# A change to a kernel

A Trainium2 kernel in raw Bass. Each change is traced through the code before it is run; then its result is given, and at the end why.

## The inputs

The reference program's inputs, by name, type and shape:

~~~text
x: float32 [8, 128, 256]
ctx_2048: float32 [8, 128, 256]
g_xattn: float32 [2]
g_ffn: float32 [2]
L0_xattn_ssm_kernel: float32 [16, 256]
L0_xattn_D: float32 [16]
L0_ffn_base_W: float32 [256, 256]
L0_ffn_router_W: float32 [32, 256]
L0_ffn_A: float32 [64, 256]
L0_ffn_B: float32 [256, 64]
L0_ffn_biases: float32 [64]
L1_xattn_wq: float32 [256, 256]
L1_xattn_bq: float32 [256]
L1_xattn_wkv: float32 [512, 256]
L1_xattn_bkv: float32 [512]
L1_xattn_wp: float32 [256, 256]
L1_xattn_bp: float32 [256]
L1_ffn_gate: float32 [8, 256]
L1_ffn_expert_bias: float32 [8]
L1_ffn_w1: float32 [8, 128, 256]
L1_ffn_w2: float32 [8, 256, 128]
L1_ffn_w3: float32 [8, 128, 256]
L1_ffn_shared_w1: float32 [128, 256]
L1_ffn_shared_w2: float32 [256, 128]
L1_ffn_shared_w3: float32 [128, 256]
~~~

## The kernel

This version passes the check below. Parts that the changes do not touch are left out, as marked.

~~~python
from contextlib import ExitStack
import concourse.bass as bass
from concourse import mybir
F32 = mybir.dt.float32
BF16 = mybir.dt.bfloat16
ALU = mybir.AluOpType
ACT = mybir.ActivationFunctionType
AX = mybir.AxisListType
P = 128
VW = 32
NB = 8
DM = 256
NH0, HD0 = 16, 8
NL = DM // P
NH1, HD1 = 16, 16
NR, RP, TOPK = 64, 2, 8
NE, HID = 8, 128
GT = 4
NG = NB // GT
EPS = 1e-5
QMAX = 127.0
SMIN = 1e-8
LORA = TOPK * 16.0 / TOPK
ROUND = 1.5 * 2.0 ** 23
GONE = -3.0e38
# ... lines 26 to 31 stand in the diff
EB_AT = BP_AT + DM
G_AT = EB_AT + NE
ROWS = G_AT + 4
class Steps:
    def __init__(self, eng, sem):
        self.eng, self.sem, self.n = eng, sem, 0
    def mark(self, ins):
        ins.then_inc(self.sem, 1)
        self.n += 1
    def wait(self):
        self.eng.wait_ge(self.sem, self.n)
def build(nc, x, ctxr, kern, consts, rows, cols, wff, bt, wkv, wqp, gate, w1, w3, w2, sw1, sw3, sw2, out):
    with ExitStack() as ctx:
        def sb(name, shape, dt=F32):
            return ctx.enter_context(nc.sbuf_tensor(name, shape, dt))
        def sem(name):
            return ctx.enter_context(nc.semaphore(name))
        PS = ctx.enter_context(nc.psum_tensor("PS", [P, 8, 512], F32))
        X = sb("X", [P, NB, DM])
        CT = sb("CT", [P, NL, NB, P])
        T_R = sb("T_R", [P, NH0 * 2 * P])
        R1 = sb("R1", [P, 12560])
        R2 = sb("R2", [P, 16384])
# ... lines 55 to 64 left out
        IDB = sb("IDB", [P, P], BF16)
# ... lines 66 to 71 left out
        RS = sb("RS", [P, NB])
# ... lines 73 to 80 left out
        I = CON[:, 0:P]
# ... lines 82 to 86 left out
        def carve(region, at=0):
            at = [at]
            def take(n, dt=F32):
                a = at[0]
                words = n if dt is F32 else n // 2
                at[0] += words
                v = region[:, a:a + words]
                return v if dt is F32 else v.bitcast(dt)
            return take
        t = carve(T_R)
# ... lines 97 to 109 left out
        t = carve(R1)
        KT = t(NB * 2 * P).rearrange("p (c b m) -> p c b m", b=NB, c=2)
        V = t(NB * NH1 * VW).rearrange("p (b h d) -> p b h d", b=NB, h=NH1)
        W1 = t(NL * NE * HID, BF16).rearrange("p (k e n) -> p k e n", k=NL, e=NE)
        W3 = t(NL * NE * HID, BF16).rearrange("p (k e n) -> p k e n", k=NL, e=NE)
        W2 = t(NE * DM, BF16).rearrange("p (e n) -> p e n", e=NE)
        SW1 = t(NL * HID).rearrange("p (k n) -> p k n", k=NL)
        SW3 = t(NL * HID).rearrange("p (k n) -> p k n", k=NL)
        SW2 = t(DM)
        GW = t(NL * NE).rearrange("p (k n) -> p k n", k=NL)
        HST = t(512)
        XPB = t(NB * DM).rearrange("p (b d) -> p b d", b=NB)
        Z0 = XPB
        t = carve(R3)
        WQI = t(4 * DM, BF16).rearrange("p (w k n) -> p w k n", w=2, k=NL)
        WQT = t(4 * DM).rearrange("p (a n) -> p a n", a=4)
        WQB = t(4 * DM, BF16).rearrange("p (a n) -> p a n", a=4)
        DG = t(2 * P).rearrange("p (a n) -> p a n", a=2)
        t = carve(R2)
        AZ = t(2 * DM).rearrange("p (a d) -> p a d", a=2)
        AT_ = t(2 * DM).rearrange("p (a d) -> p a d", a=2)
        AQ = t(2 * DM, BF16).rearrange("p (a d) -> p a d", a=2)
        AQT = t(2 * DM, BF16).rearrange("p (a k n) -> p a k n", a=2, k=NL)
        AQH = t(2 * DM).rearrange("p (a c n) -> p a c n", a=2, c=2)
        O = t(2 * DM).rearrange("p (a d) -> p a d", a=2)
        OT_ = t(2 * DM).rearrange("p (a d) -> p a d", a=2)
        OQ = t(2 * DM, BF16).rearrange("p (a d) -> p a d", a=2)
        OQT = t(2 * DM, BF16).rearrange("p (a k n) -> p a k n", a=2, k=NL)
        KBD = t(2 * 4 * P).rearrange("p (a c s m) -> p a c s m", a=2, c=2, s=2)
# ... lines 139 to 151 stand in the diff
        HT = t(2 * 512, BF16).rearrange("p (a n) -> p a n", a=2)
        AM, AS, AR = SM[:, 0:8], SM[:, 8:16], SM[:, 16:24]
        OM, OS, OR = SM[:, 24:32], SM[:, 32:40], SM[:, 40:48]
        MX1 = SM[:, 48:48 + 32].rearrange("p (a k) -> p a k", a=2)
        RO = SM[:, 80:80 + 32].rearrange("p (a k) -> p a k", a=2)
        take = carve(SM, 112)
        GE, GE1, GS, GM = (take(GT * NE).rearrange("p (b n) -> p b n", b=GT) for _ in range(4))
        GR, GL = (take(GT * NS).rearrange("p (b n) -> p b n", b=GT) for _ in range(2))
        GG = take(NB * NE).rearrange("p (b n) -> p b n", b=NB)
        L = {n: sem("ld_" + n) for n in ("x0", "x1", "kern", "lag", "g", "ctx", "k0", "k1", "k2", "k3", "con", "row", "col", "wff", "bt", "wkv",
                                         "wqp", "gate", "w1", "w3", "w2", "sw1", "sw3", "sw2")}
        ln0 = sem("ln0")
        gates = sem("gates")
        tanh = sem("tanh")
        rstd0 = sem("rstd0")
        z0 = sem("z0")
        nmr = sem("nmr")
        qtr = sem("qtr")
        qt = sem("qt")
        lag0 = sem("lag0")
        toep = sem("toep")
        wcast = sem("wcast")
# ... lines 174 to 220 left out
        a_s, a_mx, a_sub, a_et, a_ex, a_pv = (sem(n) for n in (
            "a_s",
            "a_mx",
            "a_sub",
            "a_et",
            "a_ex",
            "a_pv"))
        o_pe, o_nt = sem("o_pe"), sem("o_nt")
        o_n, o_q, o_tr, o_ev, o_mm, o_y, x3 = (sem(n) for n in (
            "o_n",
            "o_q",
            "o_tr",
            "o_ev",
            "o_mm",
            "o_y",
            "x3"))
        o_sc = sem("o_sc")
        y_d, x3_d = sem("y_d"), sem("x3_d")
        m_ln, m_rs, m_z, m_tr, m_zt, m_gl, m_ge, m_gt = (sem(n) for n in (
            "m_ln",
            "m_rs",
            "m_z",
            "m_tr",
            "m_zt",
# ... lines 245 to 259 stand in the diff
        FOLD0 = 2
        FRT = 8
        AZT = 5
        ONT = 6
        LATE = 3
        MGT = 2 * GT + 4
        block = ctx.enter_context(nc.Block())
        AB = NL * NB
        CTH = CT[:, :, :, :].rearrange("p a b n -> p (a b) n")
        QTH = QT[:, :, :, :].rearrange("p a b n -> p (a b) n")
        def dve_has(h):
            return h % 4 == 0
        def upper(eng, h):
            k = CTH[:, :, HD0 * h:HD0 * h + HD0]
            return eng.tensor_tensor(KV[:, h % RING, :, 0:32].rearrange("p c (i j) -> p c i j", i=4),
                                     k[:, :, 0:4].unsqueeze(3).to_broadcast([P, AB, 4, 8]),
                                     k.unsqueeze(2).to_broadcast([P, AB, 4, 8]), ALU.mult)
        def lower(eng, h):
            k = CTH[:, :, HD0 * h + 4:HD0 * h + 8]
            return eng.tensor_tensor(KV[:, h % RING, :, 32:48].rearrange("p c (i j) -> p c i j", i=4),
                                     k.unsqueeze(3).to_broadcast([P, AB, 4, 4]),
                                     k.unsqueeze(2).to_broadcast([P, AB, 4, 4]), ALU.mult)
        def f_bank(b):
            return 5 if b == NB - 1 else 2 + b % 2
        def a_bank(b):
            return 4 if b < 2 else 6
        def o_bank(b):
            return 6 if b < NB - LATE else (b - NB + LATE) % 2
        def acc(g, j):
            return PS[:, ((0, 1), (6, 0))[g][j // 2], DM * (j % 2):DM * (j % 2) + DM]
        GE_AT = 3
        TC = [0, 2, 4, 10, NH0]
        PLAIN = 2
        UNITS = NG * (NE + 1)
        HALF = DM
        def gates_done(g):
# ... lines 296 to 301 stand in the diff
                lo, hi = TC[n], TC[n + 1]
                sp.dma_start(T[:, lo:hi, :], bass.AP(src.tensor, lo * 384, [[1, P], [384, hi - lo], [1, 2 * P]])
                             ).then_inc(L["k%d" % n], 16)
            def rows_in(n):
                sp.dma_start(X[:, GT * n:GT * n + GT, :], x[:, GT * n:GT * n + GT, :]).then_inc(L["x%d" % n], 16)
            rows_in(0)
            sp.dma_start(CT[:, :, :, :], ctxr).then_inc(L["ctx"], 16)
            rows_in(1)
            lags(0, kern)
            sp.dma_start(WKV[:, :, :], wkv).then_inc(L["wkv"], 16)
            sp.wait_ge(L["lag"], 16)
            lags(1, lagged)
            lags(2, lagged)
            lags(3, lagged)
            sp.dma_start(WFF[:, :, :], wff).then_inc(L["wff"], 16)
            sp.dma_start(BT[:, :], bt).then_inc(L["bt"], 16)
            sp.dma_start(WST[:, 0, :].rearrange("p (k e n) -> p k e n", k=NL, e=NE), w1).then_inc(L["w1"], 16)
            sp.dma_start(WST[:, 1, :].rearrange("p (k e n) -> p k e n", k=NL, e=NE), w3).then_inc(L["w3"], 16)
            sp.wait_ge(wcast, 1)
            sp.dma_start(WST[:, 0, :].rearrange("p (e n) -> p e n", e=NE), w2).then_inc(L["w2"], 16)
# ... lines 322 to 330 stand in the diff
            nc.gpsimd.memset(ONES[:, :], 1.0).then_inc(ones_s, 1)
            nc.gpsimd.memset(EPSC[:, :], EPS).then_inc(ones_s, 1)
            nc.gpsimd.memset(GL[:, :, :], FULL).then_inc(ones_s, 1)
            pool.wait_ge(L["kern"], 16)
            nc.gpsimd.tensor_tensor(KP[:, P - 1:P], KP[:, P - 1:P], KP[:, 383:384], ALU.add).then_inc(lag0, 1)
            pool.wait_ge(L["ctx"], 16)
            for h in range(NH0):
                if not dve_has(h):
                    if h >= RING:
                        pool.wait_ge(conv, h - RING + 1)
                    if h == 3:
                        pool.wait_ge(nmr, 2)
                    upper(nc.gpsimd, h).then_inc(kv_p, 1)
                    lower(nc.gpsimd, h).then_inc(kv_p, 1)
            pool.wait_ge(conv, NH0)
            nc.gpsimd.memset(V[:, :, :, 16:17], 1.0).then_inc(v_ones, 1)
            nc.gpsimd.memset(V[:, :, :, 17:VW], 0.0).then_inc(v_ones, 1)
            def bias_values(b):
                pool.wait_ge(vev, b + 1)
                v = V[:, b, :, 0:HD1]
                nc.gpsimd.tensor_tensor(v, v, ROW[:, BV_AT:BV_AT + DM].rearrange("p (h d) -> p h d", h=NH1), ALU.add
                                        ).then_inc(v_b, 1)
            def block_keys(b):
                if b == 0:
                    pool.wait_ge(kev, 2)
                if b == GT:
                    pool.wait_ge(kev, 2 * NG)
                if b == 2:
                    pool.wait_ge(a_s0, 2)
                elif b > 2:
                    pool.wait_ge(a_s, b - 2)
                for c in range(2):
                    nc.gpsimd.tensor_tensor(KBD[:, b % 2, c], KT[:, c, b, :].unsqueeze(1).to_broadcast([P, 2, P]),
                                            MASK.unsqueeze(2).to_broadcast([P, 2, P]), ALU.mult).then_inc(kbd, 1)
            def bias_rows(b):
                pool.wait_ge(x2, b + 1)
                nc.gpsimd.tensor_tensor(XPB[:, b, :], X[:, b, :], BPG[:, :], ALU.add).then_inc(xpb, 1)
            def finish(b):
                pool.wait_ge(o_y, b + 1)
                nc.gpsimd.tensor_tensor(Y[:, b % 2, :], Y[:, b % 2, :], SWPB[:, :], ALU.mult).then_inc(o_sc, 1)
                pool.wait_ge(o_sc, b + 1)
                nc.gpsimd.tensor_tensor(X[:, b, :], Y[:, b % 2, :], XPB[:, b, :], ALU.add).then_inc(x3, 1)
# ... lines 373 to 383 stand in the diff
                pair = PR[:, :, :, :, :].rearrange("p (a b) i h j -> p b a (i h j)", a=NL)[:, b]
                nc.gpsimd.tensor_tensor(pair[:, :, 0:512], pair[:, :, 0:512], pair[:, :, 512:1024], ALU.add
                                        ).then_inc(fold, 1)
            fold_sums(FOLD0)
            bias_values(0)
            fold_sums(FOLD0 + 1)
            for b in range(1, NB - 2):
                bias_values(b)
                if b + FOLD0 + 1 < NB:
                    fold_sums(b + FOLD0 + 1)
            pool.wait_ge(prep, PREP)
            pool.wait_ge(isum, NB)
            block_keys(0)
            bias_values(NB - 2)
            bias_values(NB - 1)
            block_keys(1)
            for b in range(NB - 2):
                bias_rows(b)
            pool.wait_ge(v_dg, 3)
            for b in range(2, NB):
                block_keys(b)
                if b < 4:
# ... lines 406 to 412 left out
            for u in range(2, NG * NE):
                expert_rows(u)
        @block.scalar
        def _(act):
# ... lines 417 to 423 left out
            def rstd(sem_in, count, lo, hi, done, base):
# ... lines 425 to 428 left out
                nc.scalar.activation(RS[:, lo:hi], LNV[:, lo:hi], ACT.Exp, scale=-0.5).then_inc(done, 1)
            for n in range(2):
                rstd(ln0, NB * (n + 1), GT * n, GT * n + GT, rstd0, 2 * n)
                if n == 1:
                    act.wait_ge(L["row"], 16)
                    nc.scalar.activation(TG[:, :], ROW[:, G_AT:G_AT + 4], ACT.Exp, scale=2.0).then_inc(gates, 1)
                act.wait_ge(nmr, n + 1)
                for b in range(GT * n, GT * n + GT):
                    nc.scalar.activation(Z0[:, b, :], X[:, b, :], ACT.Identity, bias=NMR[:, b:b + 1],
                                         scale=RS[:, b:b + 1]).then_inc(z0, 1)
# ... lines 439 to 445 left out
            for c in range(4):
                act.wait_ge(prep, 3 + 3 * (c + 1))
                nc.scalar.activation(WQB[:, c, :], WQT[:, c, :], ACT.Copy, bias=-ROUND).then_inc(wq_b, 1)
# ... lines 449 to 451 left out
            def keys_out(u):
                g, c = divmod(u, 2)
                act.wait_ge(ktr, u + 1)
                nc.scalar.activation(KT[:, c, GT * g:GT * g + GT, :],
                                     PS[:, 4, :].rearrange("p (b m) -> p b m", b=GT),
# ... lines 457 to 470 left out
            def f_exp(b):
                act.wait_ge(f_mm, b + 1)
                nc.scalar.activation(FE[:, b % 2, :], PS[:, 6 + b % 2, 0:32], ACT.Exp, scale=-1.0
                                     ).then_inc(f_ex, 1)
            def f_mev(b):
                act.wait_ge(f_mt, b + 1)
                nc.scalar.activation(FMT[0:NR, b % 2, :], PS[0:NR, f_bank(b), 0:P], ACT.Copy, scale=LORA
# ... lines 478 to 480 left out
            def a_zq_(b):
                act.wait_ge(a_z, AZT * (b + 1))
                nc.scalar.activation(AQ[:, b % 2, :], AT_[:, b % 2, :], ACT.Copy, bias=-ROUND).then_inc(a_zq, 1)
# ... lines 484 to 488 left out
            def a_q0_(b):
                act.wait_ge(a_mm, b + 1)
                nc.scalar.activation(Q0[:, b % 2, :], PS[:, a_bank(b), P:P + DM], ACT.Copy, scale=AS[:, b:b + 1]
                                     ).then_inc(a_q0, 1)
            def a_q_(b):
                act.wait_ge(a_qt, b + 1)
                for c in range(2):
                    nc.scalar.activation(AQH[:, b % 2, c, :], PS[:, a_bank(b), P * c:P * c + P], ACT.Identity,
                                         bias=COL[:, c:c + 1], scale=WS[:, c:c + 1]).then_inc(a_q, 1)
            def a_exp(b, k):
                act.wait_ge(a_et, 4 * b + k + 1)
# ... lines 500 to 505 left out
            def o_q_(b):
                act.wait_ge(o_n, ONT * (b + 1))
                nc.scalar.activation(OQ[:, b % 2, :], OT_[:, b % 2, :], ACT.Copy, bias=-ROUND).then_inc(o_q, 1)
            def o_y_(b):
# ... lines 510 to 514 left out
                nc.scalar.activation(Y[:, b % 2, :], PS[:, o_bank(b), P:P + DM], ACT.Copy, scale=OS[:, b:b + 1]
# ... lines 516 to 523 left out
            def m_zt_(b):
                act.wait_ge(m_tr, b + 1)
                nc.scalar.copy(MZT[:, b // GT, :, P * (b % GT):P * (b % GT) + P],
                               PS[:, 6, 0:DM].rearrange("p (k n) -> p k n", k=NL)).then_inc(m_zt, 1)
            def m_ge_(g):
                act.wait_ge(m_gl, g + 1)
                if g >= 1:
                    act.wait_ge(m_gt, gates_done(g - 1))
                logits = PS[:, 6, 0:GT * NE].rearrange("p (b n) -> p b n", b=GT)
                if g == 0:
                    nc.scalar.activation(GE[:, :, :], logits, ACT.Exp, scale=-1.0).then_inc(m_ge, 1)
                else:
                    nc.scalar.activation(GE[:, :, :], logits, ACT.Tanh, scale=0.5).then_inc(m_ge, 1)
# ... lines 537 to 571 left out
                if s + 2 < NB:
                    a_q0_(s + 2)
                if s >= 1:
                    a_exp(s - 1, 1)
                if s + 2 < NB:
                    a_q_(s + 2)
                if 1 <= s < NB - 3:
                    a_rstd(s + 3)
                if s >= 1:
                    a_exp(s - 1, 2)
                    a_exp(s - 1, 3)
                if s >= 3:
                    o_ev_(s - 3)
                if s + 3 < NB:
                    a_zq_(s + 3)
                if s >= 3:
                    o_y_(s - 3)
                if s >= 1:
                    o_pe_(s - 1)
                if s >= 5:
                    m_zt_(s - 5)
            def last_rows(u):
# ... lines 594 to 602 stand in the diff
                if v >= 2:
                    act.wait_ge(e_ht, v - 1)
                nc.scalar.activation(HS[:, v % 2, :], PS[:, 2 + 2 * (v % 2), :], ACT.Silu).then_inc(e_si, 1)
            a_exp(NB - 1, 0)
            o_q_(NB - 3)
            a_exp(NB - 1, 1)
            m_rstd(NB - 5)
            a_exp(NB - 1, 2)
            o_ev_(NB - 3)
            a_exp(NB - 1, 3)
            m_zt_(NB - 5)
            o_y_(NB - 3)
            o_pe_(NB - 1)
            o_q_(NB - 2)
            m_rstd(NB - 4)
            o_ev_(NB - 2)
            m_ge_(0)
            o_y_(NB - 2)
            m_zt_(NB - 4)
            o_q_(NB - 1)
            m_rstd(NB - 3)
# ... lines 624 to 642 stand in the diff
            for n in range(2):
                at = slice(HALF * n, HALF * n + HALF)
                nc.scalar.activation(HS[:, v % 2, at], PS[:, 2 + 2 * (v % 2), at], ACT.Silu).then_inc(last_si, 1)
        @block.vector
        def _(dve):
            V_ = nc.vector
            st = Steps(dve, ln0)
            def head_products(h):
                if h >= RING:
                    dve.wait_ge(conv, h - RING + 1)
                upper(V_, h).then_inc(kv_d, 1)
                lower(V_, h).then_inc(kv_d, 1)
            def toeplitz(h):
                if h in TC:
                    dve.wait_ge(L["k%d" % TC.index(h)], 16)
                V_.scalar_tensor_tensor(T[:, h, 0:P], J, ROW[:, D_AT + h:D_AT + h + 1], T[:, h, 0:P],
                                        ALU.mult, ALU.add).then_inc(toep, 1)
            def q_out(b):
                dve.wait_ge(qtr, b + 1)
                V_.tensor_scalar(QT[:, :, b, :], PS[:, 4 + b % 4, 0:DM].rearrange("p (a n) -> p a n", a=NL),
                                 TG[:, 0:1], None, ALU.mult).then_inc(qt, 1)
            def units_of(h):
# ... lines 665 to 667 left out
                at = 2 * (h % 3)
                C = PS[:, at:at + 2, :].rearrange("p a (b c) -> p (a b) c", b=NB)
# ... lines 670 to 672 left out
                V_.tensor_tensor(PR[:, :, 0:4, h, :], CU, q[:, :, 0:4].unsqueeze(3).to_broadcast([P, AB, 4, 8]),
                                 ALU.mult).then_inc(prod, 1)
                V_.tensor_tensor(PR[:, :, 4:8, h, 0:4], CU[:, :, :, 4:8].rearrange("p c j i -> p c i j"), q1, ALU.mult
                                 ).then_inc(prod, 1)
                V_.tensor_tensor(PR[:, :, 4:8, h, 4:8], C[:, :, 32:48].rearrange("p c (i j) -> p c i j", i=4), q1,
                                 ALU.mult).then_inc(prod, 1)
            def stats(n):
                dve.wait_ge(L["x%d" % n], 16)
                for b in range(GT * n, GT * n + GT):
                    st.mark(V_.bn_stats(ST6[:, b, :], X[:, b, :]))
                st.wait()
                for b in range(GT * n, GT * n + GT):
                    st.mark(V_.bn_aggr(MV[:, b, :], ST6[:, b, :]))
            def shifts(n):
                dve.wait_ge(rstd0, 2 * n + 2)
                half = slice(GT * n, GT * n + GT)
                V_.scalar_tensor_tensor(NMR[:, half], MV[:, half, 0:1].rearrange("p a b -> p (a b)"), -1.0,
                                        RS[:, half], ALU.mult, ALU.mult).then_inc(nmr, 1)
# ... lines 691 to 706 left out
            s_tg.mark(V_.tensor_scalar(TG[:, :], TG[:, :], -2.0, 1.0, ALU.mult, ALU.add))
# ... lines 708 to 713 left out
            def scales(c):
                pr.wait()
                pr.mark(V_.tensor_scalar(WS[:, c:c + 1], WR[:, c:c + 1], 1.0 / QMAX, SMIN, ALU.mult, ALU.max))
# ... lines 717 to 719 left out
                pr.mark(V_.tensor_scalar(WQT[:, c, :], WQP[:, c, :], WR[:, c:c + 1], ROUND, ALU.mult, ALU.add))
            for h in range(NH0):
# ... lines 722 to 724 left out
                if h == 5:
                    pr.mark(V_.tensor_copy(IDB[:, :], I))
                    pr.mark(V_.tensor_scalar(BPG[:, :], ROW[:, BP_AT:BP_AT + DM], TG[:, 1:2], None, ALU.mult))
# ... lines 728 to 732 left out
                if h == 12:
                    assert pr.n == PREP
                    for c in range(2):
                        st_dg.mark(V_.tensor_scalar(DG[:, c, :], I, WS[:, 2 + c:3 + c], None, ALU.mult))
            dve.wait_ge(swp, 1)
            st_dg.mark(V_.tensor_scalar(SWPB[:, :], PS[:, 7, 0:DM], TG[:, 1:2], None, ALU.mult))
# ... lines 739 to 749 left out
            def f_rows(b):
# ... lines 751 to 753 left out
                V_.tensor_scalar(FZ[:, b % 2, :], X[:, b, :], MV[:, b, 0:1], RS[:, b:b + 1], ALU.subtract, ALU.mult
                                 ).then_inc(f_z, 1)
            def f_route(b, k):
# ... lines 757 to 771 left out
                elif k == 5:
                    s.mark(V_.scalar_tensor_tensor(FSP[:, a, :], FR[:, a, :], GONE, FL[:, a, :], ALU.is_equal,
                                                   ALU.mult, accum_out=FSUM[:, a:a + 1]))
                elif k == 6:
                    s.mark(V_.reciprocal(FRS[:, a:a + 1], FSUM[:, a:a + 1]))
                else:
                    s.mark(V_.scalar_tensor_tensor(FMG[:, a, :], PS[:, 6 + a, 32:96], FRS[:, a:a + 1],
                                                   FSP[:, a, :], ALU.mult, ALU.mult))
            def f_out(b):
                dve.wait_ge(f_lo, b + 1)
                V_.scalar_tensor_tensor(X[:, b, :], PS[:, 6 + b % 2, 96:352], TG[:, 2:3], X[:, b, :], ALU.mult,
                                        ALU.add).then_inc(x2, 1)
            s_al, s_az, s_on = Steps(dve, a_ln), Steps(dve, a_z), Steps(dve, o_n)
# ... lines 785 to 791 left out
            def a_quant(b, k):
                a, s = b % 2, s_az
                s.wait()
                if k == 0:
                    dve.wait_ge(a_rs, 2 * (b + 1))
                    s.mark(V_.tensor_scalar(AZ[:, a, :], X[:, b, :], MV[:, b, 0:1], RS[:, b:b + 1],
                                            ALU.subtract, ALU.mult))
                elif k == 1:
                    s.mark(V_.tensor_reduce(AM[:, b:b + 1], AZ[:, a, :], AX.X, ALU.max, apply_absolute_value=True))
                elif k == 2:
                    s.mark(V_.tensor_scalar(AS[:, b:b + 1], AM[:, b:b + 1], 1.0 / QMAX, SMIN, ALU.mult, ALU.max))
                elif k == 3:
                    s.mark(V_.reciprocal(AR[:, b:b + 1], AS[:, b:b + 1]))
                else:
                    if b >= 2:
                        dve.wait_ge(a_zq, b - 1)
                    s.mark(V_.tensor_scalar(AT_[:, a, :], AZ[:, a, :], AR[:, b:b + 1], ROUND, ALU.mult, ALU.add))
# ... lines 809 to 816 left out
            def a_subtract(b, c):
                a, ks = b % 2, slice(8 * c, 8 * c + 8)
                dve.wait_ge(a_mx, 2 * b + c + 1)
                if b >= 2:
                    dve.wait_ge(a_et, 4 * (b - 2) + 2 * c + 2)
                V_.tensor_tensor(SS[:, a, ks, :], S4[:, ks, :], MX1[:, a, ks].unsqueeze(2).to_broadcast([P, 8, P]),
                                 ALU.subtract).then_inc(a_sub, 1)
            def o_norm(b, k):
# ... lines 825 to 830 left out
                elif k == 1:
                    s.mark(V_.tensor_tensor(O[:, a, :].rearrange("p (h d) -> p h d", h=NH1), o[:, :, 0:16],
                                            RO[:, a, :].unsqueeze(2).to_broadcast([P, NH1, HD1]), ALU.mult))
                elif k == 2:
                    s.mark(V_.tensor_reduce(OM[:, b:b + 1], O[:, a, :], AX.X, ALU.max, apply_absolute_value=True))
                elif k == 3:
                    s.mark(V_.tensor_scalar(OS[:, b:b + 1], OM[:, b:b + 1], 1.0 / QMAX, SMIN, ALU.mult, ALU.max))
                elif k == 4:
                    s.mark(V_.reciprocal(OR[:, b:b + 1], OS[:, b:b + 1]))
                else:
                    if b >= 2:
                        dve.wait_ge(o_q, b - 1)
                    s.mark(V_.tensor_scalar(OT_[:, a, :], O[:, a, :], OR[:, b:b + 1], ROUND, ALU.mult, ALU.add))
            s_ml, s_mg = Steps(dve, m_ln), Steps(dve, m_gt)
# ... lines 845 to 854 left out
            def m_rows(b):
                dve.wait_ge(m_rs, 2 * (b + 1))
                V_.tensor_scalar(MX[:, b, :], X[:, b, :], MV[:, b, 0:1], RS[:, b:b + 1], ALU.subtract, ALU.mult
                                 ).then_inc(m_z, 1)
            def m_gates(g, k):
                s = s_mg
                s.wait()
                if k == 0 and g == 1:
                    dve.wait_ge(m_ge, g + 1)
                    s.mark(V_.tensor_scalar(GS[:, :, :], GE[:, :, :], 0.5, 0.5, ALU.mult, ALU.add))
# ... lines 865 to 871 left out
                elif k == 2:
                    s.mark(V_.tensor_tensor(GL[:, :, 0:NE], GS[:, :, :],
                                            ROW[:, EB_AT:EB_AT + NE].unsqueeze(1).to_broadcast([P, GT, NE]), ALU.add))
                elif k == 3:
                    for j in range(GT):
                        s.mark(V_.max(GM[:, j, :], GL[:, j, :]))
                elif k == 4:
                    for j in range(GT):
                        s.mark(V_.match_replace(GR[:, j, :], GM[:, j, :], GL[:, j, :], GONE))
                else:
                    s.mark(V_.scalar_tensor_tensor(GG[:, GT * g:GT * g + GT, :], GR[:, :, 0:NE], GONE, GS[:, :, :],
                                                   ALU.is_equal, ALU.mult))
# ... lines 884 to 948 left out
                    o_norm(s - 2, 3)
                if new:
                    a_quant(s + 3, 0)
                if norm:
                    o_norm(s - 2, 4)
                if new:
                    a_quant(s + 3, 1)
                if norm:
                    o_norm(s - 2, 5)
                if new:
                    a_quant(s + 3, 2)
                if moe:
                    m_stats(s - 4, 0)
                if new:
                    a_quant(s + 3, 3)
                if moe:
                    m_stats(s - 4, 1)
                if new:
                    a_quant(s + 3, 4)
            def finish(b):
                dve.wait_ge(o_y, b + 1)
                V_.tensor_tensor(Y[:, b % 2, :], Y[:, b % 2, :], SWPB[:, :], ALU.mult).then_inc(y_d, 1)
# ... lines 971 to 980 stand in the diff
            o_norm(NB - 2, 1)
            m_stats(NB - 4, 0)
            o_norm(NB - 2, 2)
            m_stats(NB - 4, 1)
            for k in range(3, 6):
                o_norm(NB - 2, k)
            finish(NB - 3)
            o_norm(NB - 1, 0)
            m_rows(NB - 4)
            o_norm(NB - 1, 1)
            m_stats(NB - 3, 0)
            o_norm(NB - 1, 2)
            m_stats(NB - 3, 1)
            for k in range(3, 6):
                o_norm(NB - 1, k)
            finish(NB - 2)
            m_stats(NB - 2, 0)
            m_gates(0, 0)
            m_gates(0, 1)
            m_stats(NB - 2, 1)
            m_gates(0, 2)
            m_gates(0, 3)
# ... lines 1003 to 1018 stand in the diff
                    for n in range(2):
                        at = slice(HALF * n, HALF * n + HALF)
                        dve.wait_ge(last_si, n + 1)
                        V_.tensor_tensor(HT[:, v % 2, at], HS[:, v % 2, at], PS[:, 3 + 2 * (v % 2), at], ALU.mult
                                         ).then_inc(last_ht, 1)
                    for j in range(GT):
                        b = GT * g + j
                        dve.wait_ge(last_acc, j // 2 + 1)
                        V_.scalar_tensor_tensor(X[:, b, :], acc(g, j), TG[:, 3:4], X[:, b, :], ALU.mult, ALU.add
                                                ).then_inc(x4, 1)
                    break
                dve.wait_ge(e_si, v + 1)
                if v >= 2:
                    dve.wait_ge(e_acc, v - 1)
                dst = HT[:, v % 2, :] if e >= 1 else HST
                V_.tensor_tensor(dst, HS[:, v % 2, :], PS[:, 3 + 2 * (v % 2), :], ALU.mult).then_inc(e_ht, 1)
# ... lines 1035 to 1040 stand in the diff
                    for j in range(GT):
                        b = GT * g + j
                        V_.scalar_tensor_tensor(X[:, b, :], acc(g, j),
                                                TG[:, 3:4], X[:, b, :], ALU.mult, ALU.add).then_inc(x4, 1)
        @block.tensor
        def _(pe):
            M = nc.tensor.matmul
            TR = nc.tensor.transpose
            def q_transposes(bs):
                for b in bs:
                    pe.wait_ge(z0, b + 1)
                    if b >= 4:
                        pe.wait_ge(qt, b - 3)
                    for a in range(NL):
                        ins = TR(PS[:, 4 + b % 4, P * a:P * a + P], Z0[:, b, P * a:P * a + P], I)
                    ins.then_inc(qtr, 1)
            def convolve(h):
                if h < PLAIN:
                    pe.wait_ge(toep, h + 1)
                elif h in TC:
                    pe.wait_ge(L["k%d" % TC.index(h)], 16)
                if dve_has(h):
                    pe.wait_ge(kv_d, 2 * (h // 4 + 1))
# ... lines 1064 to 1070 left out
                at = 2 * (h % 3)
                one, two = (PS[:, k, :].rearrange("p (b c) -> p b c", b=NB)[:, :, 0:48] for k in (at, at + 1))
# ... lines 1073 to 1076 left out
            q_transposes(range(GT))
            convolve(0)
            q_transposes(range(GT, NB))
# ... lines 1080 to 1082 left out
            def keys(u, k):
                g, c = divmod(u, 2)
# ... lines 1085 to 1089 left out
                ins = M(PS[:, 4, :], WKV[:, k, P * c:P * c + P],
                        CT[:, k, GT * g:GT * g + GT, :], start=(k == 0), stop=(k == NL - 1))
# ... lines 1092 to 1102 left out
            for w in range(2):
                for k in range(NL):
                    for c in range(2):
                        at = ((w * NL + k) * 2 + c) * 64
                        ins = TR(PS[:, 6, at:at + 64].bitcast(BF16), WQB[:, 2 * w + c, P * k:P * k + P], IDB[:, :])
# ... lines 1108 to 1127 left out
            def f_transpose(b):
# ... lines 1129 to 1133 left out
                for k in range(NL):
                    ins = TR(PS[:, f_bank(b), P * k:P * k + P], FZ[:, b % 2, P * k:P * k + P], I)
# ... lines 1136 to 1148 left out
            def f_mid_t(b):
                pe.wait_ge(f_rt, FRT * (b + 1))
                TR(PS[0:NR, f_bank(b), 0:P], FMG[:, b % 2, :], I).then_inc(f_mt, 1)
# ... lines 1152 to 1157 left out
            def chain_free(s):
# ... lines 1159 to 1168 left out
                else:
                    pe.wait_ge(kev, 2 * NG)
            def a_transpose(b):
                pe.wait_ge(a_zq, b + 1)
                chain_free(b - 2)
                for k in range(NL):
                    at = 64 * k
                    ins = TR(PS[:, a_bank(b), at:at + 64].bitcast(BF16), AQ[:, b % 2, P * k:P * k + P], IDB[:, :])
# ... lines 1177 to 1183 left out
            def a_q_transpose(b):
                pe.wait_ge(a_q0, b + 1)
                for c in range(2):
                    ins = TR(PS[:, a_bank(b), P * c:P * c + P], Q0[:, b % 2, P * c:P * c + P], I)
# ... lines 1188 to 1210 left out
            def a_turn(b, k):
# ... lines 1212 to 1216 left out
                for h in range(4):
                    ins = TR(PS[:, 4 + k % 2, P * h:P * h + P], SS[:, b % 2, 4 * k + h, :], I)
                ins.then_inc(a_et, 1)
            def place(h):
                return 4 * (h % 8 // 2) + 2 * (h // 8) + h % 2
            def a_values(b, k):
                if b >= 1 and k == 0:
                    pe.wait_ge(o_n, ONT * (b - 1) + 2)
# ... lines 1225 to 1233 left out
            def o_rows(b):
                pe.wait_ge(o_pe, b + 1)
                for k in range(4):
                    ins = TR(PS[:, 7, P * k:P * k + P], OTS[:, b % 2, P * k:P * k + P], I)
                ins.then_inc(o_nt, 1)
            def o_transpose(b):
# ... lines 1240 to 1248 left out
                for k in range(NL):
                    at = 64 * k
                    ins = TR(PS[:, o_bank(b), at:at + 64].bitcast(BF16), OQ[:, b % 2, P * k:P * k + P], IDB[:, :])
# ... lines 1252 to 1290 left out
            def m_transpose(b):
# ... lines 1292 to 1294 left out
                elif b == GT:
# ... lines 1296 to 1298 left out
                for k in range(NL):
                    ins = TR(PS[:, 6, P * k:P * k + P], MX[:, b, P * k:P * k + P], I)
                ins.then_inc(m_tr, 1)
            def m_logits(g):
                if g == 0:
                    pe.wait_ge(L["gate"], 16)
                pe.wait_ge(m_zt, GT * (g + 1))
                for j in range(GT):
                    for k in range(NL):
                        ins = M(PS[:, 6, NE * j:NE * j + NE], MZT[:, g, k, P * j:P * j + P], GW[:, k, :],
                                start=(k == 0), stop=(k == NL - 1))
                ins.then_inc(m_gl, 1)
            for s in range(NB):
# ... lines 1312 to 1315 left out
                if s >= 2:
                    o_rows(s - 2)
                if s + 2 < NB:
                    a_project(s + 2)
                if s >= 1:
                    a_turn(s - 1, 1)
                if s + 2 < NB:
                    a_q_transpose(s + 2)
                if s >= 1:
                    a_turn(s - 1, 2)
                    a_turn(s - 1, 3)
                if s + 1 < NB:
                    a_scores(s + 1)
                if s >= 3:
                    o_transpose(s - 3)
                if s >= 1:
                    a_values(s - 1, 0)
                    a_values(s - 1, 2)
                if s >= 3:
                    o_project(s - 3)
                if s >= 1:
                    a_values(s - 1, 1)
# ... lines 1338 to 1359 stand in the diff
                    pe.wait_ge(a_sub, 2 * NB)
                elif n == 0:
                    pe.wait_ge(a_ex, 4 * NB)
# ... lines 1363 to 1369 stand in the diff
                g, e = divmod(v, NE + 1)
                if v < UNITS - 1:
                    pe.wait_ge(e_ht, v + 1)
                if v == 0:
                    pe.wait_ge(o_y, NB)
                elif e == 0:
                    pe.wait_ge(m_ge, NG)
                for j in range(GT):
                    if e == 0 and g == 1 and j == 2:
                        pe.wait_ge(x4, 2)
                    if v == UNITS - 1 and j % 2 == 0:
                        pe.wait_ge(last_ht, j // 2 + 1)
                    src = HT[:, v % 2, :] if e >= 1 else HST
                    ins = M(acc(g, j), src[:, P * j:P * j + P],
                            W2[:, e - 1, :] if e >= 1 else SW2, start=(e == 0 and j % 2 == 0),
                            stop=(e == NE), skip_group_check=True)
                    if v == UNITS - 1 and j % 2 == 1:
                        ins.then_inc(last_acc, 1)
                if v < UNITS - 1:
                    ins.then_inc(e_acc, 1)
            pe.wait_ge(wcast, 3)
            for name in ("sw1", "sw3", "sw2"):
                pe.wait_ge(L[name], 16)
            a_turn(NB - 1, 0)
            a_turn(NB - 1, 1)
            o_rows(NB - 2)
            o_transpose(NB - 3)
            a_turn(NB - 1, 2)
            m_transpose(NB - 5)
            a_turn(NB - 1, 3)
            o_project(NB - 3)
            for k in (0, 2, 1, 3):
                a_values(NB - 1, k)
            o_transpose(NB - 2)
            o_rows(NB - 1)
            m_logits(0)
            o_project(NB - 2)
            m_transpose(NB - 4)
            e_hidden(0, 0)
            o_transpose(NB - 1)
# ... lines 1410 to 1424 stand in the diff
                e_out(v - 1)
                if v == GE_AT - 1:
                    m_logits(1)
_OUT = ((8, 128, 256), "float32")
def kernel(**inputs):
    import numpy as np
    import concourse.bacc as bacc
    from concourse.bass_utils import run_bass_kernel_spmd
    def chunks(w):
        return np.ascontiguousarray(w.reshape(-1, P, w.shape[-1]).transpose(1, 0, 2))
    i = {k: np.asarray(v) for k, v in inputs.items()}
    kp = np.zeros((NH0, 384), np.float32)
    kp[:, P - 1:P - 1 + DM] = i["L0_xattn_ssm_kernel"]
    kp[:, 383] = i["L0_xattn_D"]
    eye = np.eye(P, dtype=np.float32)
    mask = np.where(np.arange(P)[:, None] // HD1 % 2 == np.arange(2)[None], HD1 ** -0.5, 0.0)
    consts = np.concatenate([eye, eye[::-1], mask], 1)
    row = np.concatenate([i["L0_xattn_D"], i["L0_ffn_biases"], i["L1_xattn_bkv"][DM:], i["L1_xattn_bp"],
                          i["L1_ffn_expert_bias"], i["g_xattn"], i["g_ffn"]])[None]
    col = np.concatenate([i["L1_xattn_bq"].reshape(2, P).T, i["L1_xattn_bkv"][:DM].reshape(2, P).T], 1)
    a = {
        "x": i["x"].transpose(1, 0, 2),
# ... lines 1447 to 1456 left out
        "w1": i["L1_ffn_w1"].transpose(2, 0, 1).reshape(NL, P, NE, HID).transpose(1, 0, 2, 3),
        "w3": i["L1_ffn_w3"].transpose(2, 0, 1).reshape(NL, P, NE, HID).transpose(1, 0, 2, 3),
# ... lines 1459 to 1470 left out
~~~

## The check

Each version is built for the chip and then run in the instruction-level simulator with its race detector on. The run must end, and the outputs must be finite and agree with the reference within bounds. A version can fail by a data race, a semaphore race, a deadlock, NaN or inf, wrong values, a read of memory that it has not written, or a refusal by the build. The simulator fills memory that was never written with NaN and refuses most reads of bytes that still belong to an earlier tile.

## Change 1, to the kernel above

~~~diff
--- before.py
+++ after.py
@@ -26,6 +26,7 @@
 FULL = 3.0e38
 NS = 14
 RING = 6
+XS = 4
 D_AT, BIAS_AT = 0, NH0
 BV_AT = BIAS_AT + NR
 BP_AT = BV_AT + DM
@@ -139,13 +140,15 @@
         SS = t(2 * 16 * P).rearrange("p (a k m) -> p a k m", a=2, k=16)
         ET = t(2 * 16 * P).rearrange("p (a k n) -> p a k n", a=2, k=16)
         t = carve(T_R)
-        XB = t(2 * GT * DM, BF16).rearrange("p (a b d) -> p a b d", a=2, b=GT)
-        XBT = t(2 * NL * 512, BF16).rearrange("p (a k n) -> p a k n", a=2, k=NL)
+        t(2048)
         Q0 = t(2 * DM).rearrange("p (a d) -> p a d", a=2)
         Y = t(2 * DM).rearrange("p (a d) -> p a d", a=2)
         OTS = t(2 * 512).rearrange("p (a n) -> p a n", a=2)
         t = carve(R2)
         MX = QT[:, :, :, :].rearrange("p a b n -> p (a b n)").rearrange("p (b d) -> p b d", b=NB)
+        s_at = carve(SS[:, :, :, :].rearrange("p a k m -> p (a k m)"))
+        XB = s_at(XS * GT * DM, BF16).rearrange("p (a b d) -> p a b d", a=XS, b=GT)
+        XBT = s_at(XS * NL * 512, BF16).rearrange("p (a j k n) -> p a j k n", a=XS, j=GT, k=NL)
         t2 = carve(CT[:, :, :, :].rearrange("p a b n -> p (a b n)"))
         MZT = t2(NG * NL * 512).rearrange("p (g k n) -> p g k n", g=NG, k=NL)
         HS = t(2 * 512).rearrange("p (a n) -> p a n", a=2)
@@ -245,15 +248,14 @@
             "m_gl",
             "m_ge",
             "m_gt"))
-        e_xb, e_tr, e_td, e_h, e_si, e_ht, e_acc = (sem(n) for n in (
+        e_xb, e_h, e_si, e_ht, e_acc = (sem(n) for n in (
             "e_xb",
-            "e_tr",
-            "e_td",
             "e_h",
             "e_si",
             "e_ht",
             "e_acc"))
-        e_xa = sem("e_xa")
+        e_xa, e_xd = sem("e_xa"), sem("e_xd")
+        e_td = [sem("e_td%d" % n) for n in range(XS)]
         x4, stored = sem("x4"), sem("stored")
         last_si, last_ht, last_acc = sem("last_si"), sem("last_ht"), sem("last_acc")
         PREP = 15
@@ -296,6 +298,8 @@
             return MGT * (g + 1) - g
         def expert(v):
             return v - v // (NE + 1) - 1
+        def unit(u):
+            return u + 1 + u // NE
         @block.sync
         def _(sp):
             def lags(n, src):
@@ -322,9 +326,23 @@
             for name, dst, src in (("gate", GW, gate), ("sw1", SW1, sw1), ("sw3", SW3, sw3)):
                 sp.dma_start(dst, src).then_inc(L[name], 16)
             sp.dma_start(SW2, sw2).then_inc(L["sw2"], 16)
-            for b in range(NB):
+            def store(b):
                 sp.wait_ge(x4, b + 1)
                 sp.dma_start(out[b], X[:, b, :]).then_inc(stored, 16)
+            for u in range(NG * NE):
+                if u == 0:
+                    sp.wait_ge(a_et, 4 * NB)
+                sp.wait_ge(e_xb, 2 * (u + 1))
+                sp.wait_ge(e_xa, u + 1)
+                sp.wait_ge(e_xd, u + 1)
+                if u >= XS:
+                    sp.wait_ge(e_h, 2 * (unit(u - XS) + 1))
+                sp.dma_start(XBT[:, u % XS].rearrange("p j k n -> p (j k) n"),
+                             XB[:, u % XS].rearrange("p j d -> p (j d)"), transpose=True).then_inc(e_td[u % XS], 16)
+                if u >= NG * NE - GT:
+                    store(u - (NG * NE - GT))
+            for b in range(GT, NB):
+                store(b)
             sp.wait_ge(stored, 16 * NB)
         @block.gpsimd
         def _(pool):
@@ -373,11 +391,13 @@
             def expert_rows(u):
                 g, e = divmod(u, NE)
                 pool.wait_ge(m_gt, gates_done(g))
-                if u >= 2:
-                    pool.wait_ge(e_tr, u - 1)
-                for j in range(GT - 1):
+                if u == 0:
+                    pool.wait_ge(a_et, 4 * NB)
+                if u >= XS:
+                    pool.wait_ge(e_td[u % XS], 16 * (u // XS))
+                for j in range(2):
                     b = GT * g + j
-                    nc.gpsimd.tensor_scalar(XB[:, u % 2, j, :], MX[:, b, :], GG[:, b, e:e + 1], 1.0,
+                    nc.gpsimd.tensor_scalar(XB[:, u % XS, j, :], MX[:, b, :], GG[:, b, e:e + 1], 1.0,
                                             ALU.mult, ALU.mult).then_inc(e_xb, 1)
             def fold_sums(b):
                 pool.wait_ge(prod, 3 * NH0)
@@ -594,9 +614,11 @@
                 g, e = divmod(u, NE)
                 b = GT * g + GT - 1
                 act.wait_ge(m_gt, gates_done(g))
-                if u >= 2:
-                    act.wait_ge(e_tr, u - 1)
-                nc.scalar.activation(XB[:, u % 2, GT - 1, :], MX[:, b, :], ACT.Copy, scale=GG[:, b, e:e + 1]
+                if u == 0:
+                    act.wait_ge(a_et, 4 * NB)
+                if u >= XS:
+                    act.wait_ge(e_td[u % XS], 16 * (u // XS))
+                nc.scalar.activation(XB[:, u % XS, GT - 1, :], MX[:, b, :], ACT.Copy, scale=GG[:, b, e:e + 1]
                                      ).then_inc(e_xa, 1)
             def silu(v):
                 act.wait_ge(e_h, 2 * v + 1)
@@ -624,19 +646,21 @@
             o_ev_(NB - 1)
             o_y_(NB - 1)
             last_rows(0)
+            last_rows(1)
             m_zt_(NB - 3)
             m_rstd(NB - 2)
             m_rstd(NB - 1)
             silu(0)
             m_zt_(NB - 2)
-            last_rows(1)
+            last_rows(2)
             m_zt_(NB - 1)
+            last_rows(3)
             for v in range(1, UNITS - 1):
-                if (v + 2) % (NE + 1) and v + 2 < UNITS:
-                    last_rows(expert(v + 2))
                 silu(v)
                 if v == GE_AT:
                     m_ge_(1)
+                if (v + XS) % (NE + 1) and v + XS < UNITS:
+                    last_rows(expert(v + XS))
             v = UNITS - 1
             act.wait_ge(e_h, 2 * v + 1)
             act.wait_ge(e_ht, v - 1)
@@ -971,10 +995,16 @@
                 dve.wait_ge(xpb, b + 1)
                 dve.wait_ge(y_d, b - (NB - LATE) + 1)
                 V_.tensor_tensor(X[:, b, :], Y[:, b % 2, :], XPB[:, b, :], ALU.add).then_inc(x3_d, 1)
-            def turned(u):
-                dve.wait_ge(e_tr, u + 1)
-                V_.tensor_copy(XBT[:, u % 2, :, :], PS[:, 7, :].bitcast(BF16).rearrange("p (k n) -> p k n", k=NL)
-                               ).then_inc(e_td, 1)
+            def third_rows(u):
+                g, e = divmod(u, NE)
+                b = GT * g + 2
+                dve.wait_ge(m_gt, gates_done(g))
+                if u == 0:
+                    dve.wait_ge(a_et, 4 * NB)
+                if u >= XS:
+                    dve.wait_ge(e_td[u % XS], 16 * (u // XS))
+                V_.tensor_scalar(XB[:, u % XS, 2, :], MX[:, b, :], GG[:, b, e:e + 1], 1.0, ALU.mult, ALU.mult
+                                 ).then_inc(e_xd, 1)
             dve.wait_ge(ones_s, 3)
             o_norm(NB - 2, 0)
             m_rows(NB - 5)
@@ -1003,16 +1033,17 @@
             m_rows(NB - 3)
             m_gates(0, 4)
             m_gates(0, 5)
+            third_rows(0)
+            third_rows(1)
             finish(NB - 1)
             m_stats(NB - 1, 0)
             m_stats(NB - 1, 1)
             m_rows(NB - 2)
-            turned(0)
+            third_rows(2)
             m_rows(NB - 1)
+            third_rows(3)
             for v in range(UNITS):
                 g, e = divmod(v, NE + 1)
-                if v >= 1 and (v + 1) % (NE + 1) and v + 1 < UNITS:
-                    turned(expert(v + 1))
                 dve.wait_ge(e_h, 2 * v + 2)
                 if v == UNITS - 1:
                     dve.wait_ge(e_acc, v - 1)
@@ -1035,6 +1066,8 @@
                 if GE_AT < v <= GE_AT + 3:
                     m_gates(1, 2 * (v - GE_AT - 1))
                     m_gates(1, 2 * (v - GE_AT - 1) + 1)
+                if v >= 1 and (v + XS) % (NE + 1) and v + XS < UNITS:
+                    third_rows(expert(v + XS))
                 if v == NE + 1:
                     g = 0
                     dve.wait_ge(e_acc, NE + 1)
@@ -1338,22 +1371,10 @@
                     a_values(s - 1, 3)
                 if s >= 5:
                     m_transpose(s - 5)
-            def e_turn(u):
-                pe.wait_ge(e_xb, (GT - 1) * (u + 1))
-                pe.wait_ge(e_xa, u + 1)
-                if u >= 1:
-                    pe.wait_ge(e_td, u)
-                else:
-                    pe.wait_ge(o_n, ONT * (NB - 1) + 2)
-                for k in range(NL):
-                    for j in range(GT):
-                        at = 256 * k + 64 * j
-                        ins = TR(PS[:, 7, at:at + 64].bitcast(BF16), XB[:, u % 2, j, P * k:P * k + P], IDB[:, :])
-                ins.then_inc(e_tr, 1)
             def e_hidden(v, n):
                 g, e = divmod(v, NE + 1)
                 if e >= 1 and n == 0:
-                    pe.wait_ge(e_td, expert(v) + 1)
+                    pe.wait_ge(e_td[expert(v) % XS], 16 * (expert(v) // XS + 1))
                 if v >= 2:
                     pe.wait_ge((e_si, e_ht)[n], v - 1)
                 elif n == 0 and v == 0:
@@ -1363,7 +1384,7 @@
                 w, sw = ((W1, SW1), (W3, SW3))[n]
                 for k in range(NL):
                     lhs = w[:, k, e - 1, :] if e >= 1 else sw[:, k, :]
-                    rhs = XBT[:, expert(v) % 2, k, :] if e >= 1 else MZT[:, g, k, :]
+                    rhs = XBT[:, expert(v) % XS, :, k, :] if e >= 1 else MZT[:, g, k, :]
                     ins = M(PS[:, 2 + 2 * (v % 2) + n, :], lhs, rhs, start=(k == 0), stop=(k == NL - 1))
                 ins.then_inc(e_h, 1)
             def e_out(v):
@@ -1410,15 +1431,12 @@
             o_project(NB - 1)
             e_hidden(0, 1)
             m_transpose(NB - 3)
-            e_turn(0)
             m_transpose(NB - 2)
             e_hidden(1, 0)
             m_transpose(NB - 1)
             e_hidden(1, 1)
             for v in range(1, UNITS + 1):
                 if v < UNITS:
-                    if (v + 1) % (NE + 1) and v + 1 < UNITS:
-                        e_turn(expert(v + 1))
                     if v >= 2:
                         e_hidden(v, 0)
                         e_hidden(v, 1)
~~~

### Trace

1. Hunks in order.
- Constants: `XS = 4`.
- Layout: in T_R, XB and XBT become `t(2048)`. The new XB and XBT are carved from SS, four slots each, and XBT is now ordered `p a j k n`.
- Semaphores: e_tr goes, e_xd comes, and e_td becomes a list of four.
- Helper: `unit(u)`.
- Sync: a loop of 16 DMA transposes XB to XBT, with the stores interleaved.
- Pool: `expert_rows` writes j = 0, 1, and waits on e_td and a_et.
- Scalar: `last_rows` has the same waits and writes j = 3; the call order changes.
- Vector: `turned` is replaced by `third_rows`, which writes j = 2.
- Tensor: `e_turn` is removed (bank 7), the e_hidden wait changes, and the rhs becomes `XBT[:, expert(v) % XS, :, k, :]`.

2. Sizes. The old XB is 2*4*256/2 = 1024 words and the old XBT is 2*2*512/2 = 1024. `t(2048)` therefore keeps Q0, Y and OTS at their old offsets. The new XB is 4*4*256/2 = 2048 words and the new XBT is 4*2*512/2 = 2048. SS holds 2*16*128 = 4096, so the carve fills it exactly: XB is SS half 0 and XBT is half 1. XBT's n is 4096/(4*4*2) = 128. No SBUF growth.

3. Does any live data remain in SS? The readers printed are `TR(..., SS[:, b % 2, 4 * k + h, :], I)` in a_turn, which ends in `.then_inc(a_et, 1)`. Four turns for each of 8 blocks make 32. The DVE writes of SS precede those turns: a_sub is raised by a_subtract, and the hidden head of a_turn presumably waits on it. Pool, scalar, vector and sync each wait `a_et, 4 * NB` at u == 0, before their first access, and later trips follow in program order. ET is a separate piece of R2. HS and HT lie at words 0 to 1536, while SS starts at word 512+512+256+256+512+512+512+256+256+1024 = 4608. MX is the QT buffer, already written by m_rows while SS was live, so it is disjoint from SS.

4. Transpose geometry. The source is `[128, (j d)]`, 1024 bf16 columns, and column j*256 + k*128 + p lies in 128-wide block 2j + k. The destination `p (j k) n` puts that block at index 2j + k, giving XBT[p, j, k, n] = XB[n, j, 128k + p]. The matmul contracts over p within chunk k and streams j, n as 4*128 = 512 columns, the same order as `MZT[:, g, k, :]`, which m_zt_ fills at P*(b%GT). A 3-D rhs beside a flat bank output also stands in keys(), with `CT[:, k, GT * g:GT * g + GT, :]`. The order agrees.

5. Is the DMA transpose legal? The Trainium skill's DMA page asks for HWDGE, an SBUF destination, a 2-byte dtype, partitions in multiples of 16 and 32-byte alignment. The issuer is sync, the dtype is BF16 and there are 128 partitions. SS begins at byte 18432 of R2, which is 576*32; XBT is 8192 further on, and each slot is 2048 bytes. X, CT, T_R and R1 (50240 bytes = 1570*32) all keep 32-byte multiples. The skill does not say how the builder shapes a multi-block destination, so a small doubt remains there.

6. Two transposing streams would corrupt each other by the same page. All the printed transposing DMAs are issued from sync, one stream, and no printed gpsimd or scalar line issues one. Closed.

7. Producers into the DMA. For u = 0, `e_xb` 2, `e_xa` 1 and `e_xd` 1; for u = 7, 16, 8 and 8; for u = 15, 32, 16 and 16. Each semaphore has a single incrementing engine, so counts map to trips. All four j columns are covered: 0 and 1 on pool, 2 on vector, 3 on scalar.

8. Does e_td[s] ever have two DMAs in flight? Rows for u = 4 wait e_td[0] >= 16*1, and DMA 4 waits for those rows, so DMA 0 is complete before DMA 4 is issued. For u = 12 the value is 48. e_hidden for expert 5 waits e_td[1] >= 32, and for expert 15 e_td[3] >= 64. Every wait is a full multiple on its own slot's semaphore. This also orders the XB reuse after the DMA read.

9. XBT reuse. DMA u waits `e_h, 2 * (unit(u - XS) + 1)`. For u = 4, unit(0) = 1 and the wait is 4: e_hidden(1, 0) and (1, 1) are done. For u = 12, unit(8) = 8+1+1 = 10, value 22. For u = 15, unit(11) = 13, value 28. e_h rises by two per unit in PE order, so the reader is finished.

10. Call lists. `(v + 4) % 9 and v + 4 < 18`: v = 1 gives u 4, v = 4 gives u 7, v = 5 is skipped, v = 6 gives u 8 and v = 13 gives u 15. With 0 to 3 called beforehand, scalar and vector each cover 0 to 15. Pool's u = 0 and 1 lie in the left-out lines; from 2 the loop is printed.

11. Could the group 1 gates lock? third_rows(8) at v = 6 needs m_gt 23. m_gates(1, 4) and (1, 5) run earlier in the same DVE trip, since v = 6 satisfies `v <= GE_AT + 3`. Scalar's last_rows(8) follows silu(6), which is all the DVE needs to reach those gates. m_ge_(1) precedes last_rows(6) at v = 3, and PE issues m_logits(1) at v = 2. No cycle.

12. Start-up order. DVE: m_gates(0, 5), third_rows(0), third_rows(1), finish(7), stats, m_rows(6), third_rows(2), m_rows(7), third_rows(3). Below u = 4 only m_gt 12 and a_et 32 are waited for, and both hold. Scalar: last_rows(0), (1), m_zt_(5), rstd(6), rstd(7), silu(0), m_zt_(6), last_rows(2), m_zt_(7), last_rows(3), silu(1). PE: m_transpose(5), (6), e_hidden(1, 0), m_transpose(7), e_hidden(1, 1). e_hidden(1, 0) needs DMA 0, which needs only the u = 0 rows. m_transpose(7) needs m_rows(7), reached without silu(1). It advances.

13. Stores on the sync queue. After DMA 12 `store(0)` waits x4 >= 1. The DVE raises x4 to 4 at v == 9, which needs e_acc 9, that is e_out up to unit 8. That uses experts up to 7, all transposed. DMA 13 is needed only by unit 15, so there is no cycle. Blocks 4 to 7 are stored after the loop, and `stored` ends at 128.

14. Waits removed with e_turn: o_n guarded bank 7, which no MoE instruction printed now writes. Banks 0 and 1 for e_out(0) are still guarded by o_y 8, and banks 4 and 5 by `a_ex, 4 * NB`. The DVE's lost e_tr wait guarded its read of bank 7 in `turned`, which is gone.

15. MX[:, 2] and MX[:, 6] read by the same DVE that wrote them: same-engine reads need a completion wait. m_gt 12 or 23 descends from m_ge, m_gl, m_zt, m_tr and m_z, so the rows had completed. GG is waited for through m_gt itself. Operands are SBUF fp32 in and bf16 out, with an fp32 pointer scalar, legal on the vector engine.

16. Weighing. No fault was found. The riskiest new access is the sync DMA writing XBT over SS and over its own older slot, closed by `sp.wait_ge(a_et, 4 * NB)` and `sp.wait_ge(e_h, 2 * (unit(u - XS) + 1))`. What remains is whether the builder takes the eight-block transpose; a refusal is the next likeliest result. The forecast is that the version passes.

Verdict before the run: it passes the check (chance of passing: 80 in 100).

### Result

The version passed the check. It also gave the right result on a Trainium2 chip.

## Why change 1 passed

A near version failed with a semaphore race:

~~~text
SemaphoreRace: PE (I-2894) waits for semaphore $208 e_td >= 16, which can be met by SP (I-75) (incremented it to 16) and also by SP (I-79) (incremented it to 32): on hardware the wait may pass after either.
~~~

From that version to this one:

~~~diff
--- before.py
+++ after.py
@@ -249,8 +249,6 @@
             "m_ge",
             "m_gt"))
-        e_xb, e_tr, e_td, e_h, e_si, e_ht, e_acc = (sem(n) for n in (
+        e_xb, e_h, e_si, e_ht, e_acc = (sem(n) for n in (
             "e_xb",
-            "e_tr",
-            "e_td",
             "e_h",
             "e_si",
@@ -258,4 +256,5 @@
             "e_acc"))
         e_xa, e_xd = sem("e_xa"), sem("e_xd")
+        e_td = [sem("e_td%d" % n) for n in range(XS)]
         x4, stored = sem("x4"), sem("stored")
         last_si, last_ht, last_acc = sem("last_si"), sem("last_ht"), sem("last_acc")
@@ -340,5 +339,5 @@
                     sp.wait_ge(e_h, 2 * (unit(u - XS) + 1))
                 sp.dma_start(XBT[:, u % XS].rearrange("p j k n -> p (j k) n"),
-                             XB[:, u % XS].rearrange("p j d -> p (j d)"), transpose=True).then_inc(e_td, 16)
+                             XB[:, u % XS].rearrange("p j d -> p (j d)"), transpose=True).then_inc(e_td[u % XS], 16)
                 if u >= NG * NE - GT:
                     store(u - (NG * NE - GT))
@@ -396,5 +395,5 @@
                     pool.wait_ge(a_et, 4 * NB)
                 if u >= XS:
-                    pool.wait_ge(e_td, 16 * (u - XS + 1))
+                    pool.wait_ge(e_td[u % XS], 16 * (u // XS))
                 for j in range(2):
                     b = GT * g + j
@@ -619,5 +618,5 @@
                     act.wait_ge(a_et, 4 * NB)
                 if u >= XS:
-                    act.wait_ge(e_td, 16 * (u - XS + 1))
+                    act.wait_ge(e_td[u % XS], 16 * (u // XS))
                 nc.scalar.activation(XB[:, u % XS, GT - 1, :], MX[:, b, :], ACT.Copy, scale=GG[:, b, e:e + 1]
                                      ).then_inc(e_xa, 1)
@@ -1004,5 +1003,5 @@
                     dve.wait_ge(a_et, 4 * NB)
                 if u >= XS:
-                    dve.wait_ge(e_td, 16 * (u - XS + 1))
+                    dve.wait_ge(e_td[u % XS], 16 * (u // XS))
                 V_.tensor_scalar(XB[:, u % XS, 2, :], MX[:, b, :], GG[:, b, e:e + 1], 1.0, ALU.mult, ALU.mult
                                  ).then_inc(e_xd, 1)
@@ -1376,5 +1375,5 @@
                 g, e = divmod(v, NE + 1)
                 if e >= 1 and n == 0:
-                    pe.wait_ge(e_td, 16 * (expert(v) + 1))
+                    pe.wait_ge(e_td[expert(v) % XS], 16 * (expert(v) // XS + 1))
                 if v >= 2:
                     pe.wait_ge((e_si, e_ht)[n], v - 1)
~~~

The near version broke at the completion count of the transposes. Sync issues `XB` to `XBT` for u = 0, 1, 2, 3 without waiting for one transpose to complete before it issues the next, so up to four may be in flight.

The near version sent all of them to one `e_td`. PE waited `16 * (expert(v) + 1)`, which is 16 for expert 0. The message says that wait can be met by SP (I-75) or by SP (I-79), likely the transposes for u = 0 and u = 1. The rule comes from the message and from the Trainium skill's DMA page: a DMA's engines finish independently, so two DMAs in flight on one semaphore can fill a count before either has wholly landed. PE could then read an incomplete `XBT` slot 0.

Here `.then_inc(e_td[u % XS], 16)` gives each slot its own semaphore, and PE waits `16 * (expert(v) // XS + 1)`. The next DMA on slot 0, u = 4, needs e_xb 10, e_xa 5 and e_xd 5. Each of those rows comes after a wait for `e_td[0]` at 16. DMA 4 therefore cannot start before DMA 0 is complete, and 16 has one possible source. The same holds at 32 and 48.

The trace in hindsight. The forecast was right. Step 8 decided it: it asked whether two DMAs share a slot's semaphore, and closed that with the row producers' wait on `e_td[u % XS]`. Its values 16, 48, 32 and 64 recount correctly, as do 4, 22 and 28 in step 9 and 12 and 23 in steps 11 and 12. Step 16 ranked the overwrite of `XBT` as the riskiest access, whereas the near version broke at the completion count of step 8. Step 3 inferred from earlier use that `MX` is disjoint from `SS`, and the hidden head of `a_turn` was presumed. Step 10 left Pool's u = 0 and 1 to unseen lines. The pass and the right result on the chip settle the doubt of steps 5 and 16 over the eight-block transpose.

To carry over. When on-chip turns are replaced by a ring of DMAs issued ahead of their completion, check for each wait that every DMA on its semaphore that it does not count is ordered after the wait or after the DMAs that it counts. With one semaphore per slot, check also that the slot's next DMA is ordered, through its producers, after the full count of the previous one, or after the waits for that count.
